# AdaLN, ternary FFN and top-2 MoE kernel: how far the first layer runs ahead of the second, and the interleaving weights of the streams

A Trainium2 kernel in Tile, reviewed for correctness before it was run.

## The reference

~~~python
import numpy as np
import jax
import jax.numpy as jnp
def _softmax(x, axis=-1):
    return jax.nn.softmax(x, axis=axis)
def _gelu(x):
    return jax.nn.gelu(x, approximate=True)
def _silu(x):
    return jax.nn.silu(x)
def _sigmoid(x):
    return jax.nn.sigmoid(x)
def _layernorm(x, axis=-1, eps=1e-05):
    m = jnp.mean(x, axis=axis, keepdims=True)
    v = jnp.var(x, axis=axis, keepdims=True)
    return (x - m) / jnp.sqrt(v + eps)
def _scatter_add(tgt, idx, src, axis=0):
    return tgt.at[idx].add(src)
def _segment_sum(src, seg, n):
    return jax.ops.segment_sum(src, seg, n)
kernel_name = 'mk_adaln_ffn_d2_seqx_r4_6b55d6'
def setup_inputs(seed: int=0):
    np.random.seed(seed)
    _w = jnp.asarray
    def _rec_inputs():
        import jax
        import jax.numpy as jnp
        _rk = jax.random.key(seed)
        x = -0.000125 + 0.9999 * jax.random.normal(jax.random.fold_in(_rk, 1), (16, 256, 512), jnp.float32)
        _lenS = 256 - jax.random.randint(jax.random.fold_in(_rk, 7), (16,), 0, max(1, 256 // 4) + 1, jnp.int32)
        _lenS2 = 256 - jax.random.randint(jax.random.fold_in(_rk, 8), (16,), 0, max(1, 256 // 4) + 1, jnp.int32)
        cond_2048 = 7.82532e-05 + 0.0100527 * jax.random.normal(jax.random.fold_in(_rk, 11), (16, 512), jnp.float32)
        return (x, cond_2048)
    x, cond_2048 = _rec_inputs()
    def _L0_cond_setup():
        import jax, jax.numpy as jnp
        import numpy as np
        NUM_BLOCKS = 8
        NUM_LAYERS = 4
        EPS = 1e-06
        key = jax.random.key(seed)
        ks = jax.random.split(key, 6)
        B, S, H = (4, 1024, 512)
        inputs = jax.random.normal(ks[0], (B, S, H), dtype=jnp.float32)
        query_vectors = jax.random.normal(ks[1], (NUM_LAYERS, H), dtype=jnp.float32) * 0.01
        lim = float(np.sqrt(6.0 / (H + H)))
        Wk = jax.random.uniform(ks[2], (H, H), minval=-lim, maxval=lim, dtype=jnp.float32)
        Wo = jax.random.uniform(ks[3], (H, H), minval=-lim, maxval=lim, dtype=jnp.float32)
        rms_weight = jnp.ones((H,), dtype=jnp.float32)
        ln_gamma = jnp.ones((H,), dtype=jnp.float32)
        ln_beta = jnp.zeros((H,), dtype=jnp.float32)
        return {'inputs': inputs, 'layer_idx': 1, 'rms_weight': rms_weight, 'query_vectors': query_vectors, 'Wk': Wk, 'Wo': Wo, 'ln_gamma': ln_gamma, 'ln_beta': ln_beta}
    _L0_cond_all = _L0_cond_setup()
    _L0_cond_in = {k: v for k, v in _L0_cond_all.items() if k in ('rms_weight', 'Wk', 'Wo', 'ln_gamma', 'ln_beta')}
    del _L0_cond_all
    def _L0_ffn_setup():
        import jax, jax.numpy as jnp
        import numpy as np
        N_EMBD = 512
        D_FF = 4 * N_EMBD
        BATCH, SEQ = (4, 512)
        EPS = 1e-05
        def rmsnorm(x):
            return x * jax.lax.rsqrt(jnp.mean(x * x, axis=-1, keepdims=True) + 1e-06)
        def activation_quant(x):
            scale = 127.0 / jnp.clip(jnp.max(jnp.abs(x), axis=-1, keepdims=True), EPS, None)
            return jnp.clip(jnp.round(x * scale), -128, 127) / scale
        def weight_quant(w):
            scale = 1.0 / jnp.clip(jnp.mean(jnp.abs(w)), EPS, None)
            return jnp.clip(jnp.round(w * scale), -1, 1) / scale
        def bitlinear(x, w):
            xn = rmsnorm(x)
            xq = xn + jax.lax.stop_gradient(activation_quant(xn) - xn)
            wq = w + jax.lax.stop_gradient(weight_quant(w) - w)
            return jnp.einsum('bsi,oi->bso', xq, wq)
        key = jax.random.key(seed)
        k0, k1, k2, k3 = jax.random.split(key, 4)
        x = jax.random.normal(k0, (BATCH, SEQ, N_EMBD), dtype=jnp.float32)
        s_in = 1.0 / np.sqrt(N_EMBD)
        s_ff = 1.0 / np.sqrt(D_FF)
        w1 = jax.random.normal(k1, (D_FF, N_EMBD), dtype=jnp.float32) * s_in
        w2 = jax.random.normal(k2, (D_FF, N_EMBD), dtype=jnp.float32) * s_in
        w3 = jax.random.normal(k3, (N_EMBD, D_FF), dtype=jnp.float32) * s_ff
        return {'x': x, 'w1': w1, 'w2': w2, 'w3': w3}
    _L0_ffn_all = _L0_ffn_setup()
    _L0_ffn_in = {k: v for k, v in _L0_ffn_all.items() if k in ('w1', 'w2', 'w3')}
    del _L0_ffn_all
    def _L1_cond_setup():
        import jax, jax.numpy as jnp
        import numpy as np
        key = jax.random.key(seed)
        k1, k2 = jax.random.split(key)
        B, T, C, K = (4, 1024, 512, 4)
        x = jax.random.normal(k1, (B, T, C), dtype=jnp.float32)
        w = jax.random.normal(k2, (K, 1, C), dtype=jnp.float32) * 0.1
        return {'x': x, 'w': w}
    _L1_cond_all = _L1_cond_setup()
    _L1_cond_in = {k: v for k, v in _L1_cond_all.items() if k in ()}
    del _L1_cond_all
    def _L1_ffn_setup():
        import jax, jax.numpy as jnp
        import numpy as np
        K_TOP = 2
        key = jax.random.key(seed)
        k0, k1, k2 = jax.random.split(key, 3)
        B, S, D, E, F = (4, 512, 512, 8, 512)
        x = jax.random.normal(k0, (B, S, D), dtype=jnp.float32)
        Wr = jax.random.normal(k1, (D, E), dtype=jnp.float32) * 0.02
        We = jax.random.normal(k2, (E, D, F), dtype=jnp.float32) * 0.02
        be = jnp.zeros((E, F), dtype=jnp.float32)
        return {'x': x, 'Wr': Wr, 'We': We, 'be': be}
    _L1_ffn_all = _L1_ffn_setup()
    _L1_ffn_in = {k: v for k, v in _L1_ffn_all.items() if k in ('Wr', 'We', 'be')}
    del _L1_ffn_all
    return {'x': x, 'cond_2048': cond_2048, 'L0_cond_rms_weight': _L0_cond_in['rms_weight'], 'L0_cond_Wk': _L0_cond_in['Wk'], 'L0_cond_Wo': _L0_cond_in['Wo'], 'L0_cond_ln_gamma': _L0_cond_in['ln_gamma'], 'L0_cond_ln_beta': _L0_cond_in['ln_beta'], 'L0_ffn_w1': _L0_ffn_in['w1'], 'L0_ffn_w2': _L0_ffn_in['w2'], 'L0_ffn_w3': _L0_ffn_in['w3'], 'L1_ffn_Wr': _L1_ffn_in['Wr'], 'L1_ffn_We': _L1_ffn_in['We'], 'L1_ffn_be': _L1_ffn_in['be']}
def reference(x, cond_2048, L0_cond_rms_weight, L0_cond_Wk, L0_cond_Wo, L0_cond_ln_gamma, L0_cond_ln_beta, L0_ffn_w1, L0_ffn_w2, L0_ffn_w3, L1_ffn_Wr, L1_ffn_We, L1_ffn_be):
    import jax
    import jax.numpy as jnp
    def _L0_cond_ref(inputs, layer_idx, rms_weight, query_vectors, Wk, Wo, ln_gamma, ln_beta):
        import jax, jax.numpy as jnp
        import numpy as np
        NUM_BLOCKS = 8
        NUM_LAYERS = 4
        EPS = 1e-06
        B, S, H = inputs.shape
        block_size = max(1, S // NUM_BLOCKS)
        n_blocks = S // block_size
        block_repr = inputs.reshape(B, n_blocks, block_size, H).sum(axis=2)
        keys = jnp.einsum('bnh,kh->bnk', block_repr, Wk)
        rms = jnp.sqrt(jnp.mean(keys * keys, axis=-1, keepdims=True) + EPS)
        keys = keys / rms * rms_weight
        q = query_vectors[layer_idx]
        scores = jnp.einsum('bnh,h->bn', keys, q)
        attn = jax.nn.softmax(scores, axis=-1)
        attended = jnp.einsum('bn,bnh->bh', attn, block_repr)
        attended = jnp.broadcast_to(attended[:, None, :], (B, S, H))
        proj = jnp.einsum('bsh,kh->bsk', attended, Wo)
        x = inputs + proj
        mu = jnp.mean(x, axis=-1, keepdims=True)
        var = jnp.mean((x - mu) ** 2, axis=-1, keepdims=True)
        out = (x - mu) / jnp.sqrt(var + EPS) * ln_gamma + ln_beta
        return out
    def _L0_ffn_ref(x, w1, w2, w3):
        import jax, jax.numpy as jnp
        import numpy as np
        N_EMBD = 512
        D_FF = 4 * N_EMBD
        BATCH, SEQ = (4, 512)
        EPS = 1e-05
        def rmsnorm(x):
            return x * jax.lax.rsqrt(jnp.mean(x * x, axis=-1, keepdims=True) + 1e-06)
        def activation_quant(x):
            scale = 127.0 / jnp.clip(jnp.max(jnp.abs(x), axis=-1, keepdims=True), EPS, None)
            return jnp.clip(jnp.round(x * scale), -128, 127) / scale
        def weight_quant(w):
            scale = 1.0 / jnp.clip(jnp.mean(jnp.abs(w)), EPS, None)
            return jnp.clip(jnp.round(w * scale), -1, 1) / scale
        def bitlinear(x, w):
            xn = rmsnorm(x)
            xq = xn + jax.lax.stop_gradient(activation_quant(xn) - xn)
            wq = w + jax.lax.stop_gradient(weight_quant(w) - w)
            return jnp.einsum('bsi,oi->bso', xq, wq)
        h = jax.nn.silu(bitlinear(x, w1)) * bitlinear(x, w2)
        return bitlinear(h, w3)
    def _L1_cond_ref(x, w):
        import jax, jax.numpy as jnp
        import numpy as np
        K = w.shape[0]
        C = x.shape[-1]
        y = jax.lax.conv_general_dilated(x, w, window_strides=(1,), padding=[(K - 1, 0)], dimension_numbers=('NHC', 'HIO', 'NHC'), feature_group_count=C)
        return y
    def _L1_ffn_ref(x, Wr, We, be):
        import jax, jax.numpy as jnp
        import numpy as np
        K_TOP = 2
        logits = jnp.einsum('bsd,de->bse', x, Wr)
        w, sel = jax.lax.top_k(logits, K_TOP)
        w = jax.nn.softmax(w, axis=-1)
        E = We.shape[0]
        gate = jnp.einsum('bsk,bske->bse', w, jax.nn.one_hot(sel, E, dtype=w.dtype))
        out = jnp.zeros(x.shape[:2] + (We.shape[2],), dtype=x.dtype)
        for e in range(E):
            out = out + gate[..., e:e + 1] * (jnp.einsum('bsd,df->bsf', x, We[e]) + be[e])
        return out
    x = x + _L0_ffn_ref(_L0_cond_ref(x, 1, L0_cond_rms_weight, cond_2048, L0_cond_Wk, L0_cond_Wo, L0_cond_ln_gamma, L0_cond_ln_beta), L0_ffn_w1, L0_ffn_w2, L0_ffn_w3)
    x = x + _L1_ffn_ref(_L1_cond_ref(x, cond_2048[:, None, :]), L1_ffn_Wr, L1_ffn_We, L1_ffn_be)
    return x
_drawn_inputs = setup_inputs
def setup_inputs(seed=0):
    import zlib
    import numpy as np
    out = dict(_drawn_inputs(seed))
    spreads = {'L0_cond_rms_weight': (1.0, 0.2),
     'L0_cond_ln_gamma': (1.0, 0.2),
     'L0_cond_ln_beta': (0.0, 0.1),
     'L1_ffn_be': (0.0, 0.1)}
    factors = {'L1_ffn_We': 4.453}
    for name, (base, spread) in spreads.items():
        noise = np.random.default_rng([zlib.crc32(name.encode()), seed]).standard_normal(out[name].shape)
        drawn = base * np.exp(spread * noise) if base else spread * noise
        out[name] = jnp.asarray(drawn.astype(out[name].dtype))
    for name, factor in factors.items():
        out[name] = (out[name] * factor).astype(out[name].dtype)
    return out
~~~

## The kernel before

This version gave wrong values:

~~~text
output 0 (16, 256, 512): relative error 3.706e-01 (under 2e-2 is asked for); farthest at (10, 62, 132): 0.1061064600944519 for 5.675994396209717
~~~

~~~python
from contextlib import ExitStack
import numpy as np
import concourse.bass as bass
import concourse.tile as tile
from concourse import mybir
from concourse._compat import with_exitstack
from concourse.bass_types import dram_disjoint_views
F32 = mybir.dt.float32
BF16 = mybir.dt.bfloat16
I32 = mybir.dt.int32
U32 = mybir.dt.uint32
F8 = mybir.dt.float8e4
ET = mybir.EngineType
AF = mybir.ActivationFunctionType
ALU = mybir.AluOpType
AX = mybir.AxisListType
P = 128
MAGIC = 12582912.0
BIG = 3.0e38
TOP = 2
PH = 8
NBLK = 8
FAR = 1.0e6
LATE = PH
@with_exitstack
def adaln_ffn_kernel(ctx: ExitStack, tc: tile.TileContext, t: dict, out: bass.AP):
    nc = tc.nc
    x = t["x"]
    NB, _, _, C = x.shape
    B, NT = t["batch_of"].shape[1], NB * P * PH
    S = NT // B
    KC = C // P
    FF = t["w1T"].shape[1]
    KF = FF // P
    NF = FF // 512
    NE = t["We"].shape[0]
    RB = B // NB
    UR = P // RB
    UA = S // NBLK // PH
    AB = P // UA
    GC = P // PH
    NG = C // GC
    TAPS = t["cond"].shape[0]
    LAGS = TAPS // PH + 1
    assert UR * RB == P and S == UR * PH and AB * UA == P and TAPS % PH == 0
    x_v = x
    out_v = out[0:NT, :].rearrange("(n u p) c -> n u p c", u=P, p=PH)
    ROW = C + 3
    UPDATES = range(1, NB + 1)
    NS = TOP * NT // P + NE - 1
    RS = NT + P
    const = ctx.enter_context(tc.tile_pool(name="const", bufs=1))
    small = ctx.enter_context(tc.tile_pool(name="small", bufs=2))
    xp = ctx.enter_context(tc.tile_pool(name="xp", bufs=2))
    work = ctx.enter_context(tc.tile_pool(name="work", bufs=2))
    dram = ctx.enter_context(tc.tile_pool(name="dram", bufs=1, space=bass.MemoryType.DRAM))
    ps_mm = ctx.enter_context(tc.tile_pool(name="ps_mm", bufs=4, space=bass.MemoryType.PSUM))
    ps_o = ctx.enter_context(tc.tile_pool(name="ps_o", bufs=1, space=bass.MemoryType.PSUM))
    ps_t = ctx.enter_context(tc.tile_pool(name="ps_t", bufs=2, space=bass.MemoryType.PSUM))
    ps_c = ctx.enter_context(tc.tile_pool(name="ps_c", bufs=1, space=bass.MemoryType.PSUM))
    def psum(pool, shape, dtype=F32):
        return pool.tile(shape, dtype, name="acc_ps", tag="ps")
    sync = mybir.DependencyInfo(mybir.DependencyClass.Sync, mybir.DependencyReason.DATA)
    def given(pool, name, shape, engine):
        it = pool.tile(shape, F32, name=name)
        engine.dma_start(out=it, in_=t[name])
        return it
    ident = given(const, "ident", [P, P], nc.sync)
    ident16 = const.tile([P, P], BF16, name="ident16")
    nc.vector.tensor_copy(ident16, ident)
    ones = const.tile([P, P], F32, name="ones")
    nc.vector.memset(ones, 1.0)
    neg_half = const.tile([P, 2], F32, name="neg_half")
    nc.vector.memset(neg_half, -0.5)
    neg_magic = const.tile([P, 1], F32, name="neg_magic")
    nc.vector.memset(neg_magic, -MAGIC)
    w1q = const.tile([P, KC, FF], F8, name="w1q")
    w2q = const.tile([P, KC, FF], F8, name="w2q")
    w3q = const.tile([P, KF, C], F8, name="w3q")
    wm = [const.tile([P, 1], F32, name=f"wm{i}") for i in range(3)]
    gamma = const.tile([P, C], F32, name="gamma")
    beta = const.tile([P, C], F32, name="beta")
    def inv_sqrt(y, a):
        nc.gpsimd.tensor_tensor(y, a, neg_half[: a.shape[0], : a.shape[1]], ALU.pow)
    proj_d = dram.tile([B, C], F32, name="proj_d")
    routed = nc.dram_tensor("routed", (NE * RS + P, ROW), F32, kind="Internal").ap()
    rv = iter(dram_disjoint_views(routed[:, :], TOP * PH * NB + NE + 1))
    out_x1, *add_v = dram_disjoint_views(out, 1 + 2 * NS)
    add_v = iter(add_v)
    stored = []
    X = [None] * NB
    def load_x(n, engine):
        X[n] = xp.tile([P, PH, C], F32, tag="x", name="xt")
        for p in range(0, PH, 2):
            engine.dma_start(out=X[n][:, p : p + 2, :], in_=x_v[n][:, p : p + 2, :])
    cond = tc.alloc_tile_pool(name="cond", bufs=1)
    blk = given(cond, "blk", [P, t["blk"].shape[1]], nc.sync)
    load_x(0, nc.sync)
    wk = cond.tile([P, KC, C], F32, name="wk")
    nc.scalar.dma_start(out=wk, in_=t["WkT"].rearrange("(k p) f -> p k f", p=P))
    rw = cond.tile([P, C], F32, name="rw")
    nc.scalar.dma_start(out=rw, in_=t["rms_w"].partition_broadcast(P))
    query = cond.tile([P, C], F32, name="query")
    nc.scalar.dma_start(out=query, in_=t["cond"][1].partition_broadcast(P))
    batch_of = given(cond, "batch_of", [P, B], nc.scalar)
    wo = cond.tile([P, KC, C], F32, name="wo")
    nc.scalar.dma_start(out=wo, in_=t["WoT"].rearrange("(k p) f -> p k f", p=P))
    nc.scalar.dma_start(out=gamma, in_=t["ln_g"].partition_broadcast(P))
    nc.scalar.dma_start(out=beta, in_=t["ln_b"].partition_broadcast(P))
    big = tc.alloc_tile_pool(name="big", bufs=2)
    class Weight:
        def __init__(self, i, name, wq, by_rows):
            self.i, self.wq, self.by_rows = i, wq, by_rows
            self.width = wq.shape[1] * wq.shape[2]
            self.st = big.tile(list(wq.shape), F32, tag="big", name="st")
            self.part = small.tile([P, 4], F32, tag="part", bufs=3, name="part")
            src = t[name].rearrange("(k p) f -> p k f", p=P)
            for c in range(4):
                nc.sync.dma_start(out=self.chunk(self.st, c), in_=self.chunk(src, c))
        def chunk(self, it, c):
            if self.by_rows:
                return it[:, bass.ts(c, it.shape[1] // 4), :]
            return it[:, :, bass.ts(c, it.shape[2] // 4)]
        def sums(self):
            for c in range(4):
                junk = work.tile([P, 4, 512], BF16, tag="hq", name="junk")
                nc.scalar.activation(
                    junk, self.chunk(self.st, c), AF.Abs, accum_out=self.part[:, c : c + 1]
                )
            tot_ps = psum(ps_t, [P, 4])
            nc.tensor.matmul(tot_ps, lhsT=ones, rhs=self.part, start=True, stop=True)
            tot = small.tile([P, 1], F32, tag="s1", bufs=3)
            nc.vector.tensor_reduce(tot, tot_ps, AX.X, ALU.add)
            nc.vector.tensor_scalar(wm[self.i], tot, 1.0 / (P * self.width), 1e-5, ALU.mult, ALU.max)
            self.scale = const.tile([P, 1], F32, name=f"wscale{self.i}")
            nc.vector.reciprocal(self.scale, wm[self.i])
        def quantise(self, c):
            s = self.chunk(self.st, c)
            nc.vector.tensor_scalar(s, s, self.scale, 1.0, ALU.mult, ALU.min)
            nc.vector.tensor_scalar(s, s, -1.0, MAGIC, ALU.max, ALU.add)
            nc.scalar.activation(
                self.chunk(self.wq, c), s, AF.Identity, bias=neg_magic, saturate=False
            )
    def attention(n0, n1, blocks):
        R = (n1 - n0) * AB
        b0, nb = n0 * RB, (n1 - n0) * RB
        br_ps = psum(ps_c, [R, C])
        for n in range(n0, n1):
            at = AB * (NB - 2) - AB * (n - n0)
            for p, xs in blocks(n):
                nc.tensor.matmul(
                    br_ps, lhsT=blk[:, at : at + R], rhs=xs,
                    start=(n == n0 and p == 0), stop=(n == n1 - 1 and p == PH - 1),
                )
            yield
        br = cond.tile([R, C], F32, tag="br")
        nc.scalar.copy(br, br_ps)
        brT_ps = psum(ps_t, [P, KC, R])
        for k in range(KC):
            nc.tensor.transpose(brT_ps[:, k, :], br[:, bass.ts(k, P)], ident[:R, :R])
        brT = cond.tile([P, KC, R], F32, tag="brT")
        nc.vector.tensor_copy(brT, brT_ps)
        yield
        keys_ps = psum(ps_c, [R, C])
        for k in range(KC):
            nc.tensor.matmul(
                keys_ps, lhsT=brT[:, k, :], rhs=wk[:, k, :], start=(k == 0), stop=(k == KC - 1)
            )
        keysn = cond.tile([R, C], F32, tag="keysn")
        kss = small.tile([R, 1], F32, tag="s1", bufs=3)
        nc.scalar.activation(keysn, keys_ps, AF.Square, accum_out=kss)
        krms = small.tile([R, 1], F32, tag="s1", bufs=3)
        nc.vector.tensor_scalar(krms, kss, 1.0 / C, 1e-6, ALU.mult, ALU.add)
        kinv = small.tile([R, 1], F32, tag="s1", bufs=3)
        inv_sqrt(kinv, krms)
        nc.vector.scalar_tensor_tensor(keysn, keys_ps, kinv, rw[:R], ALU.mult, ALU.mult)
        nc.vector.tensor_tensor(keysn, keysn, query[:R], ALU.mult)
        score = small.tile([R, 1], F32, tag="s1", bufs=3)
        nc.vector.tensor_reduce(score, keysn, AX.X, ALU.add)
        yield
        row_ps = psum(ps_t, [1, R])
        nc.tensor.matmul(row_ps, lhsT=score, rhs=ident[:R, :R], start=True, stop=True)
        rows = [1, nb, NBLK]
        row = cond.tile(rows, F32, tag="row")
        nc.vector.tensor_copy(row.rearrange("o b n -> o (b n)"), row_ps)
        rmax = cond.tile([1, nb, 1], F32, tag="rmax")
        nc.vector.tensor_reduce(rmax, row, AX.X, ALU.max)
        nc.vector.tensor_tensor(row, row, rmax.broadcast_to(rows), ALU.subtract)
        rexp = cond.tile(rows, F32, tag="rexp")
        nc.scalar.activation(rexp, row, AF.Exp)
        rsum = cond.tile([1, nb, 1], F32, tag="rsum")
        nc.vector.tensor_reduce(rsum, rexp, AX.X, ALU.add)
        nc.vector.reciprocal(rsum, rsum)
        attn = cond.tile(rows, F32, tag="attn")
        nc.vector.tensor_tensor(attn, rexp, rsum.broadcast_to(rows), ALU.mult)
        yield
        col_ps = psum(ps_t, [R, 1])
        nc.tensor.matmul(
            col_ps, lhsT=attn.rearrange("o b n -> o (b n)"), rhs=ones[0:1, 0:1], start=True, stop=True
        )
        col = small.tile([R, 1], F32, tag="s1", bufs=3)
        nc.vector.tensor_copy(col, col_ps)
        amat = cond.tile([R, nb], F32, tag="amat")
        nc.vector.tensor_scalar(amat, batch_of[:R, :nb], col, None, ALU.mult)
        att_ps = psum(ps_t, [P, KC, nb])
        for k in range(KC):
            nc.tensor.matmul(
                att_ps[:, k, :], lhsT=br[:, bass.ts(k, P)], rhs=amat, start=True, stop=True
            )
        att = cond.tile([P, KC, nb], F32, tag="att")
        nc.vector.tensor_copy(att, att_ps)
        yield
        proj_ps = psum(ps_c, [nb, C])
        for k in range(KC):
            nc.tensor.matmul(
                proj_ps, lhsT=att[:, k, :], rhs=wo[:, k, :], start=(k == 0), stop=(k == KC - 1)
            )
        proj = cond.tile([nb, C], F32, tag="proj")
        nc.vector.tensor_copy(proj, proj_ps)
        nc.sync.dma_start(out=proj_d[b0 : b0 + nb, :], in_=proj)
        yield
    def quant_scale(ss, mx, width, n):
        ms = small.tile([P, n], F32, tag=f"ms{n}")
        nc.gpsimd.tensor_scalar(ms, ss, 1.0 / width, 1e-6, ALU.mult, ALU.add)
        r = small.tile([P, n], F32, tag=f"r{n}")
        inv_sqrt(r, ms)
        am = small.tile([P, n], F32, tag=f"am{n}")
        nc.vector.tensor_tensor(am, mx, r, ALU.mult)
        dq = small.tile([P, n], F32, tag=f"dq{n}")
        nc.vector.tensor_scalar(dq, am, 1e-5, 1.0 / 127.0, ALU.max, ALU.mult)
        iq = small.tile([P, n], F32, tag=f"iq{n}")
        nc.vector.reciprocal(iq, dq)
        sc = small.tile([P, n], F32, tag=f"sc{n}")
        nc.vector.tensor_tensor(sc, iq, r, ALU.mult)
        return sc, dq
    pbs = [None] * NB
    norm = {}
    qTs = {}
    hs, hqs, hqTs, c3s = {}, {}, {}, {}
    def layernorm(i):
        n, p0 = divmod(2 * i, PH)
        if p0 == 0:
            pbs[n] = work.tile([P, C], F32, tag="pb", bufs=1, name="pb")
            for r in range(RB):
                nc.sync.dma_start(
                    out=pbs[n][r:P:RB, :], in_=proj_d[n * RB + r].partition_broadcast(UR)
                )
        xt = X[n][:, p0 : p0 + 2, :]
        y = work.tile([P, 2, C], F32, tag="y", bufs=1)
        st = small.tile([P, 2, 6], F32, tag="bn")
        mv = small.tile([P, 2, 2], F32, tag="mv")
        for j in range(2):
            nc.gpsimd.tensor_tensor(y[:, j, :], xt[:, j, :], pbs[n], ALU.add)
            nc.vector.bn_stats(st[:, j, :], y[:, j, :])
            nc.vector.bn_aggr(mv[:, j, :], st[:, j, :])
        ve = small.tile([P, 2], F32, tag="ve")
        nc.gpsimd.tensor_scalar(ve, mv[:, :, 1], 1e-6, 1.0, ALU.add, ALU.mult)
        rstd = small.tile([P, 2], F32, tag="rstd")
        inv_sqrt(rstd, ve)
        q = work.tile([P, 2, C], BF16, tag="q", bufs=1)
        ss = small.tile([P, 2], F32, tag="ss")
        for j in range(2):
            yj = y[:, j, :]
            nc.vector.scalar_tensor_tensor(yj, yj, mv[:, j, 0:1], gamma, ALU.subtract, ALU.mult)
            nc.vector.scalar_tensor_tensor(yj, yj, rstd[:, j : j + 1], beta, ALU.mult, ALU.add)
            nc.scalar.activation(q[:, j, :], yj, AF.Square, accum_out=ss[:, j : j + 1])
        mx = small.tile([P, 2], F32, tag="mx")
        nc.vector.tensor_reduce(mx, y, AX.X, ALU.max, apply_absolute_value=True)
        sc, dq = quant_scale(ss, mx, C, 2)
        for j in range(2):
            yj = y[:, j, :]
            nc.vector.tensor_scalar(yj, yj, sc[:, j : j + 1], MAGIC, ALU.mult, ALU.add)
        nc.scalar.activation(q, y, AF.Identity, bias=neg_magic)
        norm[i] = [q, dq]
    def turn_q(i):
        q, dq = norm[i]
        qT_ps = psum(ps_t, [P, KC, 2 * P], BF16)
        for k in range(KC):
            for j in range(2):
                nc.tensor.transpose(qT_ps[:, k, bass.ts(j, P)], q[:, j, bass.ts(k, P)], ident16)
        qTs[i] = work.tile([P, KC, 2 * P], BF16, tag="qT", name="qT")
        nc.scalar.copy(qTs[i], qT_ps)
        for w in range(2):
            c = small.tile([P, 2], F32, tag=f"c{w}", name="c")
            nc.vector.tensor_scalar(c, dq, wm[w], None, ALU.mult)
            norm[i].append(c)
    def glu(m, f):
        i, j = divmod(m, 2)
        if f == 0:
            hs[m] = work.tile([P, FF], F32, tag="h", name="h")
        c1, c2 = norm[i][2:]
        acc = []
        for wq in (w1q, w2q):
            acc.append(psum(ps_mm, [P, 512]))
            for k in range(KC):
                nc.tensor.matmul(
                    acc[-1], lhsT=qTs[i][:, k, bass.ts(j, P)], rhs=wq[:, k, bass.ts(f, 512)],
                    start=(k == 0), stop=(k == KC - 1),
                )
        g = work.tile([P, 512], F32, tag="g")
        nc.scalar.activation(g, acc[0], AF.Silu, scale=c1[:, j : j + 1])
        nc.vector.scalar_tensor_tensor(
            hs[m][:, bass.ts(f, 512)], acc[1], c2[:, j : j + 1], g, ALU.mult, ALU.mult
        )
    def quant_h(m):
        h = hs.pop(m)
        hq = hqs[m] = work.tile([P, FF], BF16, tag="hq", name="hq")
        hss = small.tile([P, 1], F32, tag="hss")
        nc.scalar.activation(hq, h, AF.Square, accum_out=hss)
        hmx = small.tile([P, 1], F32, tag="hmx")
        nc.vector.tensor_reduce(hmx, h, AX.X, ALU.max, apply_absolute_value=True)
        hsc, hdq = quant_scale(hss, hmx, FF, 1)
        c3s[m] = small.tile([P, 1], F32, tag="c3", bufs=3, name="c3")
        nc.vector.tensor_tensor(c3s[m], hdq, wm[2], ALU.mult)
        nc.vector.tensor_scalar(h, h, hsc, MAGIC, ALU.mult, ALU.add)
        nc.scalar.activation(hq, h, AF.Identity, bias=neg_magic)
    def turn_h(m):
        hq = hqs.pop(m)
        half = KF // 2
        hqTs[m] = []
        for hf in range(2):
            hT_ps = psum(ps_t, [P, half, P], BF16)
            for k in range(half):
                nc.tensor.transpose(hT_ps[:, k, :], hq[:, bass.ts(hf * half + k, P)], ident16)
            hqT = work.tile([P, half, P], BF16, tag="hqT", name="hqT")
            nc.scalar.copy(hqT, hT_ps)
            hqTs[m].append(hqT)
    def down(m):
        n, p = divmod(m, PH)
        half = KF // 2
        hqT = hqTs.pop(m)
        o_ps = psum(ps_o, [P, C])
        for k in range(KF):
            nc.tensor.matmul(
                o_ps, lhsT=hqT[k // half][:, k % half, :], rhs=w3q[:, k, :],
                start=(k == 0), stop=(k == KF - 1),
            )
        xj = X[n][:, p, :]
        nc.vector.scalar_tensor_tensor(xj, o_ps, c3s.pop(m), xj, ALU.mult, ALU.add)
        if p % 2:
            stored.append(nc.sync.dma_start(out=out_x1_v[n][:, p - 1 : p + 1, :], in_=X[n][:, p - 1 : p + 1, :]))
    out_x1_v = out_x1[0:NT, :].rearrange("(n u p) c -> n u p c", u=P, p=PH)
    NM = NB * PH
    STEPS = 6 * PH
    def ffn():
        for m in range(NM + 2):
            for f in range(NF):
                if m < NM:
                    glu(m, f)
                yield
                if f == 0:
                    if m >= 2:
                        down(m - 2)
                    yield
                if f == 1 and m % 2 == 0 and m // 2 + 1 < NM // 2:
                    layernorm(m // 2 + 1)
            if 0 < m <= NM:
                turn_h(m - 1)
            if m < NM:
                quant_h(m)
            if m % 2 and m // 2 + 1 < NM // 2:
                turn_q(m // 2 + 1)
            yield
    weights = [Weight(0, "w1T", w1q, False), Weight(1, "w2T", w2q, False)]
    for _ in attention(0, 1, lambda n: ((p, X[n][:, p, :]) for p in range(PH))):
        pass
    layernorm(0)
    weights[0].sums()
    weights[1].sums()
    turn_q(0)
    for c in range(4):
        weights[0].quantise(c)
        weights[1].quantise(c)
    weights.append(Weight(2, "w3T", w3q, True))
    weights[2].sums()
    for c in range(4):
        weights[2].quantise(c)
    load_x(1, nc.sync)
    def staged(n):
        for p in range(PH):
            if n == 1:
                yield p, X[n][:, p, :]
                continue
            if p % 2 == 0:
                xs = cond.tile([P, 2, C], F32, tag="xs", bufs=1, name="xs")
                nc.scalar.dma_start(out=xs, in_=x_v[n][:, p : p + 2, :])
            yield p, xs[:, p % 2, :]
    def together(*streams):
        todo = [[0, n, it] for n, it in streams]
        while todo:
            t = min(todo, key=lambda t: t[0] / t[1])
            t[0] += 1
            if next(t[2], StopIteration) is StopIteration:
                todo.remove(t)
    def part(it, n):
        for _ in range(n):
            if next(it, StopIteration) is StopIteration:
                return
            yield
    first_layer = ffn()
    together((STEPS, part(first_layer, STEPS)), (9, attention(1, NB, staged)))
    big.release()
    cond.release()
    last = ctx.enter_context(tc.tile_pool(name="last", bufs=1))
    we = last.tile([P, NE, KC, C], F32, name="we")
    for e in range(NE):
        nc.gpsimd.dma_start(out=we[:, e], in_=t["We"][e].rearrange("(k p) f -> p k f", p=P))
    wr = last.tile([P, KC, NE], F32, name="wr")
    nc.sync.dma_start(out=wr, in_=t["Wr"].rearrange("(k p) e -> p k e", p=P))
    descend = given(last, "descend", [P, NE], nc.sync)
    before = given(last, "before", [P, P], nc.sync)
    ids = given(last, "ids", [P, NT // P], nc.sync)
    region = given(last, "region", [P, NE], nc.sync)
    index = given(last, "index", [P, NE], nc.sync)
    part_no = given(last, "part_no", [P, 2 + LATE], nc.sync)
    table = last.tile([P, 3], F32, name="table")
    def empty_rows():
        it = work.tile([P, ROW], F32, tag="y", bufs=1, name="empty")
        nc.gpsimd.memset(it, 0.0)
        nc.gpsimd.memset(it[:, C : C + TOP], FAR)
        return it
    empty = empty_rows()
    nc.scalar.dma_start(out=next(rv)[NE * RS : NE * RS + P, :], in_=empty)
    for i in range(LATE):
        nc.scalar.dma_start(out=out_x1[NT + P * i : NT + P * (i + 1), :], in_=empty[:, 0:C])
    conv_p = ctx.enter_context(tc.tile_pool(name="conv_p", bufs=2))
    moe = ctx.enter_context(tc.tile_pool(name="moe", bufs=2))
    tabp = ctx.enter_context(tc.tile_pool(name="tabp", bufs=1))
    G4 = 4
    HALO = (LAGS - 1) * RB
    def conv(n):
        got = {}
        grouped = X[n].rearrange("p a (j g) -> p g (a j)", g=NG)
        def turn(c):
            xT_ps = psum(ps_t, [P, G4, P])
            for g in range(G4):
                nc.tensor.transpose(xT_ps[:, g, :], grouped[:, c * G4 + g, :], ident)
            xT = conv_p.tile([P, G4, HALO + P], F32, tag="xT", name="xT")
            nc.gpsimd.memset(xT[:, :, 0:HALO], 0.0)
            nc.scalar.copy(xT[:, :, HALO:], xT_ps)
            taps = []
            for g in range(c * G4, (c + 1) * G4):
                taps.append(conv_p.tile([P, LAGS, P], F32, tag="taps", bufs=5, name="taps"))
                nc.sync.dma_start(out=taps[-1], in_=t["toep"][:, g])
            got[c] = xT, taps
        turn(0)
        yield
        for c in range(NG // G4):
            if c + 1 < NG // G4:
                turn(c + 1)
            xT, taps = got.pop(c)
            cv_ps = psum(ps_c, [P, G4, P])
            for g in range(G4):
                for lag in range(LAGS):
                    at = HALO - RB * lag
                    nc.tensor.matmul(
                        cv_ps[:, g, :], lhsT=xT[:, g, at : at + P], rhs=taps[g][:, lag, :],
                        start=(lag == 0), stop=(lag == LAGS - 1),
                    )
            nc.vector.tensor_copy(grouped[:, c * G4 : (c + 1) * G4, :], cv_ps)
            yield
    CONV_STEPS = 1 + NG // G4
    full = [P, PH, NE]
    both = [P, TOP, PH, NE]
    def top(v, sel):
        m = small.tile([P, PH, 1], F32, tag="m")
        nc.vector.tensor_reduce(m, v, AX.X, ALU.max)
        eq = tabp.tile(full, F32, tag="eq")
        nc.vector.tensor_tensor(eq, v, m.broadcast_to(full), ALU.is_equal)
        nc.vector.tensor_tensor(eq, eq, descend.unsqueeze(1).broadcast_to(full), ALU.mult)
        lead = small.tile([P, PH, 1], F32, tag="lead")
        nc.vector.tensor_reduce(lead, eq, AX.X, ALU.max)
        nc.vector.tensor_tensor(sel, eq, lead.broadcast_to(full), ALU.is_equal)
        return m
    state = {"next": region, "full": None, "listed": None}
    def route(n):
        cv = X[n]
        lg_ps = psum(ps_o, full)
        cvTs = {}
        def turn(p):
            cT_ps = psum(ps_t, [P, KC, P])
            for k in range(KC):
                nc.tensor.transpose(cT_ps[:, k, :], cv[:, p, bass.ts(k, P)], ident)
            cvTs[p] = moe.tile([P, KC, P], F32, tag="xT", name="cvT")
            nc.scalar.copy(cvTs[p], cT_ps)
        turn(0)
        yield
        for p in range(PH):
            if p + 1 < PH:
                turn(p + 1)
            cvT = cvTs.pop(p)
            for k in range(KC):
                nc.tensor.matmul(
                    lg_ps[:, p, :], lhsT=cvT[:, k, :], rhs=wr[:, k, :], start=(k == 0), stop=(k == KC - 1)
                )
            yield
        lg = tabp.tile(full, F32, tag="lg")
        nc.vector.tensor_copy(lg, lg_ps)
        sel = tabp.tile(both, F32, tag="sel")
        m1 = top(lg, sel[:, 0])
        nc.vector.scalar_tensor_tensor(lg, sel[:, 0], -BIG, lg, ALU.mult, ALU.add)
        m2 = top(lg, sel[:, 1])
        dm = small.tile([P, PH, 1], F32, tag="dm")
        nc.vector.tensor_tensor(dm, m1, m2, ALU.subtract)
        th = small.tile([P, PH], F32, tag="th")
        nc.scalar.activation(th, dm.rearrange("p j o -> p (j o)"), AF.Tanh, scale=0.5)
        ends = tabp.tile([P, TOP, PH, 3], F32, tag="ends")
        nc.vector.tensor_scalar(ends[:, 0, :, 2], th, 0.5, 0.5, ALU.mult, ALU.add)
        nc.vector.tensor_scalar(ends[:, 1, :, 2], th, -0.5, 0.5, ALU.mult, ALU.add)
        nc.gpsimd.memset(ends[:, :, :, 0:2], FAR)
        for i in range(TOP):
            nc.gpsimd.tensor_copy(ends[:, i, :, i], ids[:, n * PH : (n + 1) * PH])
        picked = tabp.tile(full, F32, tag="picked")
        nc.vector.tensor_tensor(picked, sel[:, 0], sel[:, 1], ALU.add)
        sums = picked
        for d in (1, 2, 4):
            nxt = tabp.tile(full, F32, tag=f"sums{d % 4}")
            nc.vector.tensor_copy(nxt[:, 0:d], sums[:, 0:d])
            nc.vector.tensor_tensor(nxt[:, d:PH], sums[:, d:PH], sums[:, 0 : PH - d], ALU.add)
            sums = nxt
        mine = sums[:, PH - 1, :]
        rk_ps = psum(ps_o, [P, 2, NE])
        nc.tensor.matmul(rk_ps[:, 0, :], lhsT=before, rhs=mine, start=True, stop=True)
        nc.tensor.matmul(rk_ps[:, 1, :], lhsT=ones, rhs=mine, start=True, stop=True)
        base = state["next"]
        at = tabp.tile([P, NE], F32, tag="at")
        nc.vector.tensor_tensor(at, rk_ps[:, 0, :], base, ALU.add)
        nxt = state["next"] = small.tile([P, NE], F32, tag="next", name="nxt")
        nc.vector.tensor_tensor(nxt, rk_ps[:, 1, :], base, ALU.add)
        nc.vector.tensor_tensor(sums, sums, picked, ALU.subtract)
        nc.vector.tensor_tensor(sums, sums, at.unsqueeze(1).broadcast_to(full), ALU.add)
        nc.vector.tensor_tensor(sel, sel, sums.unsqueeze(1).broadcast_to(both), ALU.mult)
        slot = tabp.tile([P, TOP, PH], U32, tag="slot")
        with nc.allow_low_precision(reason="whole numbers below 2**24"):
            nc.vector.tensor_reduce(slot, sel, AX.X, ALU.add)
        yield
        for p in range(PH):
            for i in range(TOP):
                pay = conv_p.tile([P, ROW], F32, tag="pay", bufs=2, name="pay")
                nc.scalar.activation(pay[:, 0:C], cv[:, p, :], AF.Identity, scale=ends[:, i, p, 2:3])
                nc.gpsimd.tensor_copy(pay[:, C:ROW], ends[:, i, p, :])
                nc.gpsimd.indirect_dma_start(
                    out=next(rv), out_offset=bass.IndirectOffsetOnAxis(ap=slot[:, i, p : p + 1], axis=0),
                    in_=pay[:, :], in_offset=None,
                )
            yield
    ROUTE_STEPS = 1 + PH + 1 + PH
    nc.vector.memset(table, 0.0)
    def append(n, first):
        end = tabp.tile([P, NE], F32, tag="t_end", bufs=2)
        start = state["listed"]
        if start is None:
            start = tabp.tile([P, 1], F32, tag="t_zero")
            nc.vector.memset(start, 0.0)
        nc.vector.tensor_tensor_scan(end, ones[:, 0:NE], n, start, ALU.mult, ALU.add)
        beg = tabp.tile([P, NE], F32, tag="t_beg")
        nc.vector.tensor_tensor(beg, end, n, ALU.subtract)
        state["listed"] = end[:, NE - 1 : NE]
        gt = tabp.tile([P, NE], F32, tag="t_gt")
        nc.vector.tensor_scalar(gt, end, part_no[:, 0:1], None, ALU.is_gt)
        hit = tabp.tile([P, NE], F32, tag="t_hit")
        nc.vector.scalar_tensor_tensor(hit, beg, part_no[:, 0:1], gt, ALU.is_le, ALU.mult)
        off = tabp.tile([P, NE], F32, tag="t_off")
        nc.vector.scalar_tensor_tensor(off, beg, -float(P), first, ALU.mult, ALU.add)
        nc.vector.tensor_scalar(off, off, part_no[:, 1:2], None, ALU.add)
        new = tabp.tile([P, 3], F32, tag="t_new")
        hit3 = tabp.tile([P, 3, NE], F32, tag="t_hit3")
        nc.vector.tensor_tensor(hit3[:, 0], hit, off, ALU.mult)
        nc.vector.tensor_tensor(hit3[:, 1], hit, index, ALU.mult)
        nc.vector.tensor_copy(hit3[:, 2], hit)
        nc.vector.tensor_reduce(new, hit3, AX.X, ALU.add)
        nc.vector.tensor_tensor(table, table, new, ALU.add)
    def update(final):
        filled = tabp.tile([P, NE], F32, tag="t_filled")
        nc.vector.tensor_tensor(filled, state["next"], region, ALU.subtract)
        if final:
            behind_i = tabp.tile([P, NE], I32, tag="t_behind")
            nc.vector.tensor_copy(behind_i, state["next"])
        low = tabp.tile([P, NE], F32, tag="t_low")
        nc.vector.tensor_scalar(low, filled, 1.0 / P, -0.5 + 0.5 / P, ALU.mult, ALU.add)
        nc.vector.tensor_scalar(low, low, MAGIC, None, ALU.add)
        tiles = tabp.tile([P, NE], F32, tag="t_tiles", bufs=2)
        nc.vector.tensor_scalar(tiles, low, -MAGIC, None, ALU.add)
        n, first = tiles, region
        if state["full"] is not None:
            n = tabp.tile([P, NE], F32, tag="t_n")
            nc.vector.tensor_tensor(n, tiles, state["full"], ALU.subtract)
            first = tabp.tile([P, NE], F32, tag="t_first")
            nc.vector.scalar_tensor_tensor(first, state["full"], float(P), region, ALU.mult, ALU.add)
        append(n, first)
        state["full"] = tiles
        if final:
            empty = empty_rows()
            for e in range(NE):
                r = nc.values_load(
                    behind_i[0:1, e : e + 1], engines=[ET.SP], min_val=0, max_val=NE * RS - P,
                    skip_runtime_bounds_check_because="no region has more than NT rows filled",
                )
                nc.sync.dma_start(out=next(rv)[bass.ds(r, P), :], in_=empty)
            some = tabp.tile([P, NE], F32, tag="t_some")
            nc.vector.tensor_scalar(some, filled, 1.0 / P, None, ALU.mult)
            nc.vector.tensor_tensor(some, some, tiles, ALU.is_gt)
            first = tabp.tile([P, NE], F32, tag="t_first")
            nc.vector.scalar_tensor_tensor(first, tiles, float(P), region, ALU.mult, ALU.add)
            append(some, first)
            none = tabp.tile([P, 1], F32, tag="t_none")
            nc.vector.tensor_scalar(none, table[:, 2:3], -1.0, 1.0, ALU.mult, ALU.add)
            nc.vector.scalar_tensor_tensor(
                table[:, 0:1], none, float(NE * RS), table[:, 0:1], ALU.mult, ALU.add
            )
        rhs = work.tile([P, 2, NS], F32, tag="g", name="rhs")
        for i in range(2):
            nc.vector.tensor_scalar(rhs[:, i, :], ident[:, 0:NS], table[:, i : i + 1], None, ALU.mult)
        sp_ps = psum(ps_o, [P, 2, NS])
        nc.tensor.matmul(
            sp_ps.rearrange("p a s -> p (a s)"), lhsT=ones, rhs=rhs.rearrange("p a s -> p (a s)"),
            start=True, stop=True,
        )
        tab = tabp.tile([P, 2, NS], I32, tag="t_tab", bufs=2)
        nc.vector.tensor_copy(tab, sp_ps)
        return tab
    class Adds:
        def __init__(self):
            self.before, self.turn = [], []
        def next(self, *after):
            self.before, self.turn = [*self.turn, *after], []
        def __call__(self, view, ye, idx):
            d = nc.gpsimd.indirect_dma_start(
                out=view, out_offset=bass.IndirectOffsetOnAxis(ap=idx, axis=0),
                in_=ye, in_offset=None, compute_op=ALU.add,
            )
            for it in self.before:
                tc.add_manual_dep(d.ins, it.ins.name, sync, reason="turns of adding to the output's rows")
            self.turn.append(d)
    adds = Adds()
    def experts(s0, s1, tab, rows_in, late=False):
        why = "the table holds rows and experts of its own making"
        got = {}
        held = []
        def load(s):
            xg = moe.tile([P, ROW], F32, tag="xg", bufs=2, name="xg")
            r = nc.values_load(
                tab[0:1, 0, s : s + 1], engines=[ET.SP], min_val=0, max_val=NE * RS,
                skip_runtime_bounds_check_because=why,
            )
            nc.sync.dma_start(out=xg, in_=routed[bass.ds(r, P), :])
            e = nc.values_load(
                tab[0:1, 1, s : s + 1], engines=[ET.SP], min_val=0, max_val=NE - 1,
                skip_runtime_bounds_check_because=why,
            )
            bias = moe.tile([P, C], F32, tag="bias", bufs=1, name="bias")
            nc.sync.dma_start(
                out=bias, in_=t["be"][bass.ds(e, 1), :].rearrange("o c -> (o c)").partition_broadcast(P)
            )
            oi = small.tile([P, TOP], U32, tag="oi", bufs=LATE + 3, name="oi")
            spare = part_no[:, 2 + s % LATE : 3 + s % LATE]
            if late:
                nc.vector.tensor_scalar(oi, xg[:, C : C + TOP], spare, None, ALU.min)
            else:
                nc.vector.scalar_tensor_tensor(
                    oi[:, 0:1], xg[:, C : C + 1], spare, xg[:, C + 1 : C + 2], ALU.min, ALU.min
                )
            got[s] = [xg, oi, bias]
        def turn(s):
            xg = got[s][0]
            xT_ps = psum(ps_t, [P, KC, P])
            for k in range(KC):
                nc.tensor.transpose(xT_ps[:, k, :], xg[:, bass.ts(k, P)], ident)
            xT = moe.tile([P, KC, P], F32, tag="xT", name="xT")
            nc.scalar.copy(xT, xT_ps)
            got[s].append(xT)
        load(s0)
        if s0 + 1 < s1:
            load(s0 + 1)
        turn(s0)
        yield
        late_y = None
        for s in range(s0, s1):
            if s + 2 < s1:
                load(s + 2)
            if s + 1 < s1:
                turn(s + 1)
            yield
            xg, oi, bias, xT = got.pop(s)
            e = nc.values_load(
                tab[0:1, 1, s : s + 1], engines=[ET.PE], min_val=0, max_val=NE - 1,
                skip_runtime_bounds_check_because=why,
            )
            e_ps = psum(ps_mm, [P, C])
            for k in range(KC):
                last_mm = nc.tensor.matmul(
                    e_ps, lhsT=xT[:, k, :], rhs=we[:, bass.ds(e, 1), k, :].rearrange("p o f -> p (o f)"),
                    start=(k == 0), stop=(k == KC - 1),
                )
                if k == 1:
                    yield
            if late:
                if (s - s0) % PH == 0:
                    late_y = xp.tile([P, PH, C], F32, tag="x", name="late_y")
                ye = late_y[:, (s - s0) % PH, :]
            else:
                ye = moe.tile([P, C], F32, tag="ye", bufs=2, name="ye")
            nc.vector.scalar_tensor_tensor(ye, bias, xg[:, C + 2 : C + 3], e_ps, ALU.mult, ALU.add)
            held.append((ye, oi))
            if late:
                if (s - s0) % PH == 0:
                    adds.next(*(rows_in if s == s0 else ()))
                adds(next(add_v), ye, oi[:, 0:1])
                if (s - s0) % PH == PH - 1 or s + 1 == s1:
                    adds.next()
                    for y, i in held:
                        adds(next(add_v), y, i[:, 1:2])
                    held.clear()
            else:
                while len(held) > (s + 1 < s1):
                    y, i = held.pop(0)
                    adds.next(last_mm, *rows_in)
                    rows_in = []
                    adds(next(add_v), y, i[:, 0:1])
            yield
    def steps(s0, s1):
        return 1 + 3 * (s1 - s0)
    def behind(n):
        yield from conv(n)
        yield from route(n)
        if n + 2 < NB:
            load_x(n + 2, nc.sync)
    done = 0
    moe_part = None
    for n in range(1, NB + 1):
        streams = [((CONV_STEPS + ROUTE_STEPS) * 4 // 3, behind(n - 1))]
        if n < NB:
            streams.append((STEPS, part(first_layer, STEPS)))
        else:
            for _ in first_layer:
                pass
        if moe_part is not None:
            streams.append(moe_part)
        together(*streams)
        tab = update(n == NB)
        end = NS if n == NB else TOP * P * PH * n // P - (NE - 1)
        it = experts(done, end, tab, list(stored[: PH // 2 * n]), late=n == NB)
        moe_part = (steps(done, end), it)
        done = end
    for _ in moe_part[1]:
        pass
def _constants(b, s, ne):
    p = np.arange(P)
    nt = b * s
    nb = nt // (P * PH)
    rb = b // nb
    ab = rb * NBLK
    blk = np.zeros((P, ab * (2 * nb - 3)), np.float32)
    blk[p, ab * (nb - 2) + p % rb * NBLK + p // rb // (P // ab)] = 1.0
    batch_of = (p[:, None] // NBLK == np.arange(b)[None, :]).astype(np.float32)
    descend = np.broadcast_to(np.arange(ne, 0, -1, dtype=np.float32), (P, ne))
    e = np.broadcast_to(np.arange(ne, dtype=np.float32), (P, ne))
    n, ph = np.divmod(np.arange(nt // P), PH)
    spare = [nt + P * i + p for i in range(LATE)]
    return {
        "ident": np.eye(P, dtype=np.float32),
        "blk": blk,
        "batch_of": batch_of,
        "descend": descend,
        "before": (p[:, None] < p[None, :]).astype(np.float32),
        "ids": (n[None, :] * P * PH + p[:, None] * PH + ph[None, :]).astype(np.float32),
        "region": e * (nt + P),
        "index": e,
        "part_no": np.stack([p, P * p, *spare], 1).astype(np.float32),
    }
def _toeplitz(taps):
    n, c = taps.shape
    gc = P // PH
    lags = n // PH + 1
    t = np.zeros((PH, gc, c // gc, lags, PH, gc), taps.dtype)
    ch = np.arange(gc)
    for i in range(PH):
        for o in range(PH):
            for lag in range(lags):
                d = PH * lag + o - i
                if 0 <= d < n:
                    t[i, ch, :, lag, o, ch] = taps[n - 1 - d].reshape(gc, c // gc)
    return t.reshape(P, c // gc, lags, P)
def kernel(**inputs):
    import concourse.bacc as bacc
    from concourse.bass_utils import run_bass_kernel_spmd
    a = {k: np.asarray(v) for k, v in inputs.items()}
    x, we = a["x"], a["L1_ffn_We"]
    b, s, c = x.shape
    rb = P * PH // s
    given = {
        "x": x.reshape(b // rb, rb, s // PH, PH, c).transpose(0, 2, 1, 3, 4).reshape(-1, P, PH, c),
        "cond": a["cond_2048"],
        "toep": _toeplitz(a["cond_2048"]),
        "rms_w": a["L0_cond_rms_weight"],
        "WkT": a["L0_cond_Wk"].T,
        "WoT": a["L0_cond_Wo"].T,
        "ln_g": a["L0_cond_ln_gamma"],
        "ln_b": a["L0_cond_ln_beta"],
        "w1T": a["L0_ffn_w1"].T,
        "w2T": a["L0_ffn_w2"].T,
        "w3T": a["L0_ffn_w3"].T,
        "Wr": a["L1_ffn_Wr"],
        "We": we,
        "be": a["L1_ffn_be"],
        **_constants(b, s, we.shape[0]),
    }
    given = {k: np.ascontiguousarray(v) for k, v in given.items()}
    nc = bacc.Bacc("TRN2", target_bir_lowering=False, num_devices=1)
    t = {
        k: nc.dram_tensor(f"in_{k}", v.shape, mybir.dt.from_np(v.dtype), kind="ExternalInput").ap()
        for k, v in given.items()
    }
    n = b * s
    out = nc.dram_tensor(
        "out_0", (n + LATE * P, c), mybir.dt.from_np(x.dtype), kind="ExternalOutput"
    ).ap()
    with tile.TileContext(nc) as tc:
        adaln_ffn_kernel(tc, t, out)
    r = run_bass_kernel_spmd(nc, [{f"in_{k}": v for k, v in given.items()}], core_ids=[0])
    y = r.results[0]["out_0"][:n].reshape(b // rb, s // PH, rb, PH, c)
    return np.ascontiguousarray(y.transpose(0, 2, 1, 3, 4)).reshape(x.shape)
~~~

## The change

The second layer's convolution and routing of a block of 1024 tokens must start only when the first layer has added its result to all eight phases of that block. The first layer's generator finishes a token tile two rounds after starting it, so it now gets `AHEAD = 6 + 2` extra steps before the second layer begins, and stays that far ahead in every later round. `behind(n)` is given a larger weight, so that it finishes earlier in its round and the next `load_x` is issued before the first layer's layer norm needs that block.

~~~diff
--- before.py
+++ after.py
@@ -340,9 +340,9 @@
         if p % 2:
             stored.append(nc.sync.dma_start(out=out_x1_v[n][:, p - 1 : p + 1, :], in_=X[n][:, p - 1 : p + 1, :]))
     out_x1_v = out_x1[0:NT, :].rearrange("(n u p) c -> n u p c", u=P, p=PH)
     NM = NB * PH
-    STEPS = 6 * PH
+    STEPS, AHEAD = 6 * PH, 6 + 2
     def ffn():
         for m in range(NM + 2):
             for f in range(NF):
                 if m < NM:
@@ -397,9 +397,9 @@
             if next(it, StopIteration) is StopIteration:
                 return
             yield
     first_layer = ffn()
-    together((STEPS, part(first_layer, STEPS)), (9, attention(1, NB, staged)))
+    together((STEPS + AHEAD, part(first_layer, STEPS + AHEAD)), (9, attention(1, NB, staged)))
     big.release()
     cond.release()
     last = ctx.enter_context(tc.tile_pool(name="last", bufs=1))
     we = last.tile([P, NE, KC, C], F32, name="we")
@@ -727,9 +727,9 @@
             load_x(n + 2, nc.sync)
     done = 0
     moe_part = None
     for n in range(1, NB + 1):
-        streams = [((CONV_STEPS + ROUTE_STEPS) * 4 // 3, behind(n - 1))]
+        streams = [((CONV_STEPS + ROUTE_STEPS) * 2, behind(n - 1))]
         if n < NB:
             streams.append((STEPS, part(first_layer, STEPS)))
         else:
             for _ in first_layer:
~~~

## The check

The check is the build for the chip, then a run in the instruction-level simulator with its race detector on. The run must end, and the outputs must be finite and agree with the reference within bounds. The ways it can end:

A. it passes
B. a data race: two accesses to the same memory (SBUF, PSUM or DRAM) that nothing orders, a PSUM bank conflict among them
C. a semaphore race: a wait that different increments can meet, or an increment or clear that is not ordered with a wait and can change what the wait sees
D. deadlock or hang: instructions wait on each other for ever, whether the build finds the cycle, the simulator stops, or the run times out
E. NaN or inf turns up in an output or on the way
F. wrong values: finite, but they differ from the reference by more than the check allows
G. a read of memory that was never written or still holds another tile's data, or an access out of bounds
H. the build refuses the kernel: no space, an operand or instruction that the hardware rules do not allow, or a check of the builder such as low-precision accumulation
I. the chip stops the program with an error

## The review, before the run

Dependencies follow the order in which the Python generators emit instructions. The question is therefore what each `together` call emits before what.

**Sizes.** NB = 4, RB = 4, PH = 8, NF = 4, NM = 32. `ffn()` yields six times per m: twice for f = 0, once each for f = 1, 2, 3, and once at the end.

**The old fault.** After 48 calls, m = 0..7 are done, but `down(m - 2)` has reached only `down(5)`. `conv(0)` could therefore read X[0] before phases 6 and 7 were added. The reported worst row, 62, has phase 6, which fits. With 56 calls, call 56 is the second of m = 9 and emits `down(7)`. Later rounds end at calls 104 and 152, which emit `down(15)` and `down(23)`, and the last round drains the generator. This part is closed.

**`load_x(n + 2)` against layer norm.** `layernorm(8)` is the first to use X[2]. It is emitted in call 88, local call 32 of round 1. `behind(0)` has 27 yields, so its 28th call, which runs `load_x`, comes at 27/54 = 0.5, after local call 24. The old weight 36 would have put it after local call 36, leaving X[2] as None. The new weight is needed and right. Round 2 has the same distances for X[3].

**`proj_d`, first layer against `attention(1, NB, staged)`.** This is the doubtful place. The weights are now 56 and 9. Attention yields three times for blocks 1..3, then after brT, keys, softmax, att and proj. The write `nc.sync.dma_start(out=proj_d[b0 : b0 + nb, :], in_=proj)` of rows 4..15 is thus in its eighth call. `together` picks that call only when 7/9 < a/56, so a = 44 first-layer calls come first.

The reader of rows 4..7 is `layernorm(4)`: `divmod(8, PH)` gives n = 1, p0 = 0, so it loads `proj_d[n * RB + r]`. It is emitted at m = 6 after the f = 1 yield. Calls 1..36 cover m = 0..5; call 37 emits `glu(6, 0)`, call 38 `down(4)`, call 39 `glu(6, 1)`, and call 40 `layernorm(4)`.

Call 40 precedes the write, which follows call 44. With the old weight 48 the write followed call 38, so the order held by two calls. The attention weight stayed at 9 while the other grew.

No earlier instruction writes rows 4..7; `attention(0, 1, ...)` wrote rows 0..3 only. The load has no writer to wait for, and the later write is merely ordered behind it. This is not a race. It is a deterministic read of DRAM that was never written, which the simulator holds as NaN. If nothing stopped the run, `pbs[1]` would become NaN, `nc.gpsimd.tensor_tensor(y[:, j, :], xt[:, j, :], pbs[n], ALU.add)` would spread it, and layer norm, quantisation and the matmuls would carry it into X[1]. Routing on NaN logits would then also spoil `slot`.

**Checked and found safe.**
- `xp` has two slots. X[2] takes X[0]'s slot after `route(0)` and the stores, and `late_y` comes after the last `behind`.
- `stored[: PH // 2 * n]` is long enough: eight entries exist after round 1 and four are taken.
- `qTs` and `norm` for m = 8 and 9 are ready: `turn_q(4)` is emitted at the end of m = 7.
- `big` and `cond` are released after attention ends; the extra eight FFN steps use only `const`, `work`, `small`, `xp` and PSUM.
- PSUM tags and bufs are unchanged. `conv` and `attention` share `ps_c` but do not overlap in emission.
- The order of `adds` and the calls of `update(n)` after each round are unchanged.

The place that deserves the least trust is the `together` of `STEPS + AHEAD` against 9. The open point is whether the unwritten read is reported as NaN or as the read itself.

A 4%, B 2%, C 1%, D 3%, E 50%, F 6%, G 31%, H 2%, I 1%.

Forecast: E

## The result

The version produced NaN or inf.

~~~text
NonfiniteError: proj_d_99 has 16384 nan elements, 100%
~~~

## The repair

A later version passed the same check. Against the failing version:

~~~diff
--- before.py
+++ after.py
@@ -398,7 +398,7 @@
                 return
             yield
     first_layer = ffn()
-    together((STEPS + AHEAD, part(first_layer, STEPS + AHEAD)), (9, attention(1, NB, staged)))
+    together((STEPS + AHEAD, part(first_layer, STEPS + AHEAD)), (18, attention(1, NB, staged)))
     big.release()
     cond.release()
     last = ctx.enter_context(tc.tile_pool(name="last", bufs=1))
~~~

## Why

The fault is an emission order: a read of `proj_d` is traced before the write that should feed it. The failing line is `together((STEPS + AHEAD, part(first_layer, STEPS + AHEAD)), (9, attention(1, NB, staged)))`. It stretches the first stream from 48 to 56 steps and leaves the other weight at 9.

**The write.** `attention(1, NB, staged)` yields three times for blocks 1 to 3, then after `brT`, `score`, `attn` and `att`. The DMA `out=proj_d[b0 : b0 + nb, :]` is in its eighth call, with b0 = 4 and nb = 12, so it covers rows 4 to 15. `together` runs the stream with the smallest ratio, the first layer on a tie. The eighth call needs 7/9 < a/56, so 44 first-layer calls are emitted before it.

**The read.** `ffn()` yields six times per m, so m = 6 holds calls 37 to 42. Call 40 resumes after the f = 1 yield and runs `layernorm(4)`. There `divmod(2 * i, PH)` gives n = 1, p0 = 0, and four DMAs read `proj_d[n * RB + r].partition_broadcast(UR)`, rows 4 to 7. Call 40 comes before the write.

Only `attention(0, 1, ...)` wrote `proj_d` earlier, and only rows 0 to 3. The loads have no earlier writer to wait for, so they read unwritten DRAM, which the simulator fills with NaN.

**The message.** `proj_d_99 has 16384 nan elements, 100%` fits one of these DMAs. UR = 128/4 = 32 and C = 512, so one broadcast row is 32 × 512 = 16384 elements. The whole tensor has only 16 × 512 = 8192. Rows 0 to 3 were written before `layernorm(0)`, and blocks 2 and 3 are normalised only in later rounds, so a row from 4 to 7 is left.

In the version before, 7/9 < a/48 put the write after call 38, ahead of call 40. That version ended with wrong values and no NaN.

**The repair.** Changing 9 to 18 is the whole repair. The eighth call then needs 7/18 < a/56, so the write follows call 22, and call 40 reads written rows that the framework can order. This cures the order; no check is silenced. By the same arithmetic 11 would be the smallest sufficient weight (the write after call 36), while 10 puts the write after call 40 and fails; both not run.

**Lines with no part in it.** `(CONV_STEPS + ROUTE_STEPS) * 2` acts only in later rounds and stays in the passing version. `AHEAD` did have a part, since its eight steps are what moved the write past the read, but it also stays. It closes the earlier fault, since 56 calls reach `down(7)` where 48 reached only `down(5)`.

**Not settled.** The message does not say which of the four rows was read first. No run separates `AHEAD` from the `* 2` weight. The suffix `_99` is not explained.

## On a chip

Yes, it would do harm on a chip. The program order in the code makes the loads of rows 4 to 7 come before the write, so layer norm of block 1 would add whatever those DRAM bytes held before, giving wrong values for batches 4 to 7 unless those bytes already held the right rows, or NaN if the bytes happen to be NaN. This rests on the code; nothing shown says what unwritten DRAM holds there, and no chip run is shown.

## The review in hindsight

The review was right about the cause and the letter. The deciding step was counting generator calls for the writer and the reader of one buffer: "Call 40 precedes the write, which follows call 44." It then compared the old weights, under which the write followed call 38, and so saw that the change had used up a margin of two calls.

It also closed the race reading by noting that the load has no earlier writer to wait for and that the later write is ordered behind the load. It left open whether the simulator would report NaN or the read itself, and the result settled that for NaN.

One detail came only with the result. The report names the DMA's source `proj_d`, not `pbs[1]` or the layer norm, and its count fits the 32 × 512 elements that `partition_broadcast(UR)` gives.

## What to carry to other kernels

When streams are interleaved by ratio, changing one stream's length and weight can move any emission point of the others against it. Recount, for each buffer passed between streams, the call that writes it and the call that first reads it, with the scheduler's formula and tie rule. A framework that derives dependencies in traced order cannot repair a read emitted before its write: the read is not made to wait for that write and takes whatever is in memory. If one ratio is adjusted for a shift, check every other ratio that meets the same stream.
